# A change to a kernel

A Trainium2 kernel in Tile for eight cores. Each change is traced through the code before it is run; then its result is given, and at the end why.

## The inputs

From the reference program:

~~~python
kernel_name = 'mk_adj_preln_d1_adj_r2_c908dc'
_drawn_inputs = setup_float32
def setup_float32(seed: int=0):
    np.random.seed(seed)
    _w = jnp.asarray
    def _rec_inputs():
        import jax
        import jax.numpy as jnp
        _gk = jax.random.key(0)
        x = -8.776e-05 + 1 * jax.random.normal(jax.random.fold_in(_gk, 1), (10000, 128), jnp.float32)
        _a = jax.random.bernoulli(jax.random.fold_in(_gk, 2), 0.0002, (10000, 10000))
        _a = jnp.logical_or(_a, jnp.eye(10000, dtype=bool))
        _af = _a.astype(jnp.float32)
        _af = _af * jax.random.uniform(jax.random.fold_in(_gk, 3), (10000, 10000), jnp.float32, 0.05, 1)
        adj = _af
        return (x, adj)
    x, adj = _rec_inputs()
    def _L0_gnn_setup():
        import jax, jax.numpy as jnp
        import numpy as np
        N_USER = 10000
        N_ITEM = 10000
        HID = 128
        key = jax.random.key(0)
        k1, k2, k3, k4, k5, k6, k7 = jax.random.split(key, 7)
        scale = 1.0 / np.sqrt(HID)
        return {'user_feat': jax.random.normal(k1, (N_USER, HID), dtype=jnp.float32), 'item_feat': jax.random.normal(k2, (N_ITEM, HID), dtype=jnp.float32), 'adj': jax.random.uniform(k3, (N_USER, N_ITEM), dtype=jnp.float32), 'W_item': jax.random.uniform(k4, (HID, HID), dtype=jnp.float32, minval=-scale, maxval=scale), 'b_item': jax.random.uniform(k5, (HID,), dtype=jnp.float32, minval=-scale, maxval=scale), 'W_user': jax.random.uniform(k6, (HID, HID), dtype=jnp.float32, minval=-scale, maxval=scale), 'b_user': jax.random.uniform(k7, (HID,), dtype=jnp.float32, minval=-scale, maxval=scale)}
    _L0_gnn_all = _L0_gnn_setup()
    _L0_gnn_in = {k: v for k, v in _L0_gnn_all.items() if k in ('item_feat', 'W_item', 'b_item', 'W_user', 'b_user')}
    del _L0_gnn_all
    return {'x': x, 'adj': adj, 'L0_gnn_item_feat': _L0_gnn_in['item_feat'], 'L0_gnn_W_item': _L0_gnn_in['W_item'], 'L0_gnn_b_item': _L0_gnn_in['b_item'], 'L0_gnn_W_user': _L0_gnn_in['W_user'], 'L0_gnn_b_user': _L0_gnn_in['b_user']}
def setup_float32(seed=0):
    import zlib
    import numpy as np
    out = dict(_drawn_inputs(seed))
    spreads = {}
    factors = {}
    for name, (base, spread) in spreads.items():
        noise = np.random.default_rng([zlib.crc32(name.encode()), seed]).standard_normal(out[name].shape)
        drawn = base * np.exp(spread * noise) if base else spread * noise
        out[name] = jnp.asarray(drawn.astype(out[name].dtype))
    for name, factor in factors.items():
        out[name] = (out[name] * factor).astype(out[name].dtype)
    return out
def setup_inputs():
    return {k: jnp.asarray(v).astype(jnp.bfloat16) for k, v in setup_float32(0).items()}
~~~

## The kernel

This version passes the check below.

~~~python
from concourse import bass, mybir, masks
BF = mybir.dt.bfloat16
F32 = mybir.dt.float32
U32 = mybir.dt.uint32
AF = mybir.ActivationFunctionType
OP = mybir.AluOpType
GROUP = [list(range(8))]
def input_shard_spec():
    rows = (("core_a", "core_b", "hbm"), None)
    return {"adj": rows, "x": rows}
def kernel(tc, ins, outs):
    nc = tc.nc
    adj, x, out = ins["adj"], ins["x"], outs[0]
    feat = ins["L0_gnn_item_feat"]
    R = 1250
    NT = 10
    P = 128
    NQ = 40
    pid = nc.sync.partition_id()
    q0 = nc.s_assert_within(nc.sync.snap(5 * pid - (pid // 7)), 0, 34)
    with (
        tc.sbuf_pool(name="const", bufs=1) as cp,
        tc.sbuf_pool(name="nat", bufs=3) as natp,
        tc.sbuf_pool(name="tr", bufs=2) as trp,
        tc.sbuf_pool(name="wk", bufs=2) as wk,
        tc.psum_pool(name="ps", bufs=2) as psp,
        tc.psum_pool(name="pso", bufs=3) as pso,
    ):
        fl = cp.tile([P, 12, P], BF, name="fl")
        nc.gpsimd.memset(fl[:, 10:12, :], 0.0)
        fgrp = feat[:, :]
        for a in range(4):
            src = fgrp[bass.ds(q0 * 64 + 2500 * a, 320), :].rearrange("(q c e) f -> c q (e f)", q=5, c=32, e=2)
            nc.sync.dma_start(out=fl[32 * a:32 * a + 32, 0:10, :].rearrange("p (q e) f -> p q (e f)", e=2), in_=src)
            nc.sync.dma_start(
                out=fl[32 * a:32 * a + 2, 10:12, :].rearrange("p e f -> p (e f)"),
                in_=feat[2500 * a + 2496:2500 * a + 2500, :].rearrange("(c e) f -> c (e f)", e=2),
            )
        wi = cp.tile([P, P], BF, name="wi")
        wu = cp.tile([P, P], BF, name="wu")
        bi = cp.tile([1, P], BF, name="bi")
        bu = cp.tile([1, P], BF, name="bu")
        nc.scalar.dma_start(out=wi[:], in_=ins["L0_gnn_W_item"][:, :])
        nc.scalar.dma_start(out=wu[:], in_=ins["L0_gnn_W_user"][:, :])
        nc.scalar.dma_start(out=bi[:], in_=ins["L0_gnn_b_item"][:].rearrange("(o f) -> o f", o=1))
        nc.scalar.dma_start(out=bu[:], in_=ins["L0_gnn_b_user"][:].rearrange("(o f) -> o f", o=1))
        xs = cp.tile([P, NT, P], BF, name="xs")
        nc.gpsimd.memset(xs[:, NT - 1, :], 0.0)
        nc.scalar.dma_start(out=xs[:, 0:9, :], in_=x[0:1152, :].rearrange("(t p) f -> p t f", p=P))
        nc.scalar.dma_start(out=xs[0:98, 9, :], in_=x[1152:1250, :])
        ident = cp.tile([P, P], BF, name="ident")
        masks.make_identity(nc, ident[:])
        ones = cp.tile([1, P], BF, name="ones")
        nc.gpsimd.memset(ones[:], 1.0)
        tmask = cp.tile([1, 4, 32], BF, name="tmask")
        nc.gpsimd.memset(tmask[:], 0.0)
        nc.gpsimd.memset(tmask[:, :, 0:2], 1.0)
        eps = cp.tile([P, 1], F32, name="eps")
        nc.gpsimd.memset(eps[:], 1e-5)
        wT = cp.tile([P, 2, P], BF, name="wT")
        pw = psp.tile([P, 4, P], BF, name="ptr")
        nc.tensor.transpose(pw[:, 0, :], wi[:], ident[:])
        nc.tensor.transpose(pw[:, 1, :], wu[:], ident[:])
        nc.scalar.copy(wT[:], pw[:, 0:2, :])
        hl = cp.tile([P, 12, P], BF, name="hl")
        fT = cp.tile([P, 12, P], BF, name="fT")
        for g in range(3):
            pt = psp.tile([P, 4, P], BF, name="ptr")
            for k in range(4):
                nc.tensor.transpose(pt[:, k, :], fl[:, 4 * g + k, :], ident[:])
            nc.scalar.copy(fT[:, 4 * g:4 * g + 4, :], pt[:])
        for g in range(3):
            ph = psp.tile([P, 4, P], F32, name="ph")
            for k in range(4):
                u = 4 * g + k
                lb = tmask[:].rearrange("o a c -> o (a c)") if u >= 10 else ones[:]
                nc.tensor.matmul(ph[:, k, :], lhsT=lb, rhs=bi[:], start=True, stop=False)
                nc.tensor.matmul(ph[:, k, :], lhsT=fT[:, u, :], rhs=wT[:, 0, :], start=False, stop=True)
            nc.scalar.copy(hl[:, 4 * g:4 * g + 4, :], ph[:])
        hs = cp.tile([P, 8, 10 * P], BF, name="hs")
        with tc.collective(replica_groups=GROUP, shared_outs=[hs[:]], sems=1) as cc:
            (recv,) = cc.sems
            inc = cc.remote_dma_broadcast_einops(
                hs[:], hl[:, 0:10, :].rearrange("p u f -> p (u f)"), remote_sem=recv, repeat="R p f -> S p R f")
            cc.wait_inc(recv, inc, acquire=[hs[:]])
        def hblk(q, e):
            if q == 39:
                return hl[:, 10 + e, :]
            r, i = (q // 5, q % 5) if q < 35 else (7, q - 34)
            return hs[:, r, (2 * i + e) * P:(2 * i + e + 1) * P]
        uT = cp.tile([P, NT, P], BF, name="uT")
        st = cp.tile([P, NT, 6], F32, name="st")
        mv = cp.tile([P, NT, 2], F32, name="mv")
        for t in range(NT):
            nc.vector.bn_stats(st[:, t, :], xs[:, t, :])
        for t in range(NT):
            nc.vector.bn_aggr(mv[:, t, :], st[:, t, :])
        rstd = cp.tile([P, NT], F32, name="rstd")
        nmr = cp.tile([P, NT], F32, name="nmr")
        nc.scalar.activation(rstd[:], mv[:, :, 1], AF.Sqrt, bias=eps[:], scale=1.0)
        nc.vector.reciprocal(rstd[:], rstd[:])
        nc.vector.scalar_tensor_tensor(nmr[:], mv[:, :, 0], -1.0, rstd[:], OP.mult, OP.mult)
        un = cp.tile([P, NT, P], BF, name="un")
        for t in range(NT):
            nc.scalar.activation(un[:, t, :], xs[:, t, :], AF.Relu, bias=nmr[:, t:t + 1], scale=rstd[:, t:t + 1])
        for t0 in range(0, NT, 4):
            n = min(4, NT - t0)
            pt = psp.tile([P, 4, P], BF, name="ptr")
            for k in range(n):
                nc.tensor.transpose(pt[:, k, :], un[:, t0 + k, :], ident[:])
            nc.scalar.copy(uT[:, t0:t0 + n, :], pt[:, 0:n, :])
        osb = cp.tile([P, NT, P], BF, name="osb")
        for t in range(NT):
            nat = natp.tile([P, 4, 2560], BF, name="nat")
            nb = 4 if t < NT - 1 else 3
            for a in range(4):
                src = adj[t * P:t * P + 32 * nb, 2500 * a:2500 * a + 2500].rearrange("(n r) f -> r n f", r=32)
                nc.sync.dma_start(out=nat[32 * a:32 * a + 32, 0:nb, 0:2500], in_=src)
            nc.gpsimd.memset(nat[:, 0:nb, 2500:2560], 0.0)
            if nb == 3:
                nc.gpsimd.memset(nat[:, 3, :], 0.0)
                for a in range(4):
                    nc.sync.dma_start(out=nat[32 * a:32 * a + 2, 3, 0:2500], in_=adj[1248:1250, 2500 * a:2500 * a + 2500])
            tr = trp.tile([P, NQ, 4, 64], BF, name="tr")
            for b in range(4):
                nc.vector.transpose(tr[:, :, b, :].bitcast(U32), nat[:, b, :].bitcast(U32).rearrange("p (q r) -> p q r", r=32))
            po = pso.tile([P, P], F32, name="po")
            nc.tensor.matmul(po[:], lhsT=ones[:], rhs=bu[:], start=True, stop=False)
            nc.tensor.matmul(po[:], lhsT=uT[:, t, :], rhs=wT[:, 1, :], start=False, stop=False)
            for q in range(NQ):
                trv = tr[:, q, :, :].rearrange("p b (r e) -> p (b r) e", e=2)
                for e in range(2):
                    nc.tensor.matmul(po[:], lhsT=trv[:, :, e], rhs=hblk(q, e), start=False, stop=(q == NQ - 1 and e == 1))
            nc.vector.scalar_tensor_tensor(osb[:, t, :], po[:], 0.0, xs[:, t, :], OP.max, OP.add)
        every = cp.tile([P, 8, NT * P], BF, name="every")
        with tc.collective(replica_groups=GROUP, shared_outs=[every[:]], sems=1) as cc:
            (recv,) = cc.sems
            inc = cc.remote_dma_broadcast_einops(
                every[:], osb[:].rearrange("p t f -> p (t f)"), remote_sem=recv, repeat="R p f -> S p R f")
            cc.wait_inc(recv, inc, acquire=[every[:]])
        for r in range(8):
            ev = every[:, r, :].rearrange("p (t f) -> p t f", f=P)
            nc.sync.dma_start(out=out[r * R:r * R + 1152, :].rearrange("(t p) f -> p t f", p=P), in_=ev[:, 0:9, :])
            nc.scalar.dma_start(out=out[r * R + 1152:r * R + 1250, :], in_=ev[0:98, 9, :])
~~~

## The check

Each version is built for the chip and then run in the instruction-level simulator with its race detector on. The run must end, and the outputs must be finite and agree with the reference within bounds. A version can fail by a data race, a semaphore race, a deadlock, NaN or inf, wrong values, a read of memory that it has not written, or a refusal by the build. The simulator fills memory that was never written with NaN and refuses most reads of bytes that still belong to an earlier tile. Tile gives a tile its slot at its first write; tiles of one tag take their slots in the order in which the code first writes them, while other ready work may be reordered; a deadlock over slots is found when the kernel is built.

## Change 1, to the kernel above

~~~diff
--- before.py
+++ after.py
@@ -1,144 +1,189 @@
 from concourse import bass, mybir, masks
+from concourse.libnrt import CoreAddress, get_dma_mask_from_physical
+from concourse.replica_groups import logical_to_physical_core_id
 BF = mybir.dt.bfloat16
 F32 = mybir.dt.float32
 U32 = mybir.dt.uint32
 AF = mybir.ActivationFunctionType
 OP = mybir.AluOpType
 GROUP = [list(range(8))]
+P = 128
+R = 1250
+NT = 10
+NQ = 40
+HQ = 20
 def input_shard_spec():
     rows = (("core_a", "core_b", "hbm"), None)
     return {"adj": rows, "x": rows}
+def peer(arm, rank):
+    phys = logical_to_physical_core_id(arm.logical - arm.logical % 8 + rank, arm.node_id_4)
+    to = CoreAddress.from_physical(phys)
+    same = phys == arm.pa.phys
+    return to, (0xFFFF if same else get_dma_mask_from_physical(arm.pa.phys, phys))
 def kernel(tc, ins, outs):
     nc = tc.nc
     adj, x, out = ins["adj"], ins["x"], outs[0]
     feat = ins["L0_gnn_item_feat"]
-    R = 1250
-    NT = 10
-    P = 128
-    NQ = 40
-    pid = nc.sync.partition_id()
-    q0 = nc.s_assert_within(nc.sync.snap(5 * pid - (pid // 7)), 0, 34)
+    pid = nc.scalar.partition_id()
+    q0 = nc.s_assert_within(nc.scalar.snap(5 * pid - (pid // 7)), 0, 34,
+                            skip_runtime_bounds_check_because="partition_id is in range(8)")
     with (
         tc.sbuf_pool(name="const", bufs=1) as cp,
-        tc.sbuf_pool(name="nat", bufs=3) as natp,
-        tc.sbuf_pool(name="tr", bufs=2) as trp,
+        tc.sbuf_pool(name="nat", bufs=6) as natp,
+        tc.sbuf_pool(name="tr", bufs=6) as trp,
         tc.sbuf_pool(name="wk", bufs=2) as wk,
         tc.psum_pool(name="ps", bufs=2) as psp,
         tc.psum_pool(name="pso", bufs=3) as pso,
     ):
         fl = cp.tile([P, 12, P], BF, name="fl")
         nc.gpsimd.memset(fl[:, 10:12, :], 0.0)
-        fgrp = feat[:, :]
         for a in range(4):
-            src = fgrp[bass.ds(q0 * 64 + 2500 * a, 320), :].rearrange("(q c e) f -> c q (e f)", q=5, c=32, e=2)
-            nc.sync.dma_start(out=fl[32 * a:32 * a + 32, 0:10, :].rearrange("p (q e) f -> p q (e f)", e=2), in_=src)
-            nc.sync.dma_start(
+            src = feat[bass.ds(q0 * 64 + 2500 * a, 320), :].rearrange("(q c e) f -> c q (e f)", q=5, c=32, e=2)
+            nc.scalar.dma_start(out=fl[32 * a:32 * a + 32, 0:10, :].rearrange("p (q e) f -> p q (e f)", e=2), in_=src)
+        for a in range(4):
+            nc.scalar.dma_start(
                 out=fl[32 * a:32 * a + 2, 10:12, :].rearrange("p e f -> p (e f)"),
                 in_=feat[2500 * a + 2496:2500 * a + 2500, :].rearrange("(c e) f -> c (e f)", e=2),
             )
         wi = cp.tile([P, P], BF, name="wi")
         wu = cp.tile([P, P], BF, name="wu")
-        bi = cp.tile([1, P], BF, name="bi")
-        bu = cp.tile([1, P], BF, name="bu")
-        nc.scalar.dma_start(out=wi[:], in_=ins["L0_gnn_W_item"][:, :])
-        nc.scalar.dma_start(out=wu[:], in_=ins["L0_gnn_W_user"][:, :])
-        nc.scalar.dma_start(out=bi[:], in_=ins["L0_gnn_b_item"][:].rearrange("(o f) -> o f", o=1))
-        nc.scalar.dma_start(out=bu[:], in_=ins["L0_gnn_b_user"][:].rearrange("(o f) -> o f", o=1))
+        bias = cp.tile([P, 2, P], BF, name="bias")
+        nc.gpsimd.memset(bias[:], 0.0)
+        nc.sync.dma_start(out=wi[:], in_=ins["L0_gnn_W_item"][:, :])
+        nc.sync.dma_start(out=wu[:], in_=ins["L0_gnn_W_user"][:, :])
+        nc.sync.dma_start(out=bias[0:1, 0, :], in_=ins["L0_gnn_b_item"][:].rearrange("(o f) -> o f", o=1))
+        nc.sync.dma_start(out=bias[0:1, 1, :], in_=ins["L0_gnn_b_user"][:].rearrange("(o f) -> o f", o=1))
         xs = cp.tile([P, NT, P], BF, name="xs")
-        nc.gpsimd.memset(xs[:, NT - 1, :], 0.0)
-        nc.scalar.dma_start(out=xs[:, 0:9, :], in_=x[0:1152, :].rearrange("(t p) f -> p t f", p=P))
-        nc.scalar.dma_start(out=xs[0:98, 9, :], in_=x[1152:1250, :])
+        nc.gpsimd.memset(xs[:, 8:10, :], 0.0)
         ident = cp.tile([P, P], BF, name="ident")
         masks.make_identity(nc, ident[:])
-        ones = cp.tile([1, P], BF, name="ones")
-        nc.gpsimd.memset(ones[:], 1.0)
-        tmask = cp.tile([1, 4, 32], BF, name="tmask")
+        ones = cp.tile([P, P], BF, name="ones")
+        nc.gpsimd.memset(ones[:], 0.0)
+        nc.gpsimd.memset(ones[0:1, :], 1.0)
+        tmask = cp.tile([P, 4, 32], BF, name="tmask")
         nc.gpsimd.memset(tmask[:], 0.0)
-        nc.gpsimd.memset(tmask[:, :, 0:2], 1.0)
-        eps = cp.tile([P, 1], F32, name="eps")
-        nc.gpsimd.memset(eps[:], 1e-5)
+        nc.gpsimd.memset(tmask[0:1, :, 0:2], 1.0)
         wT = cp.tile([P, 2, P], BF, name="wT")
         pw = psp.tile([P, 4, P], BF, name="ptr")
         nc.tensor.transpose(pw[:, 0, :], wi[:], ident[:])
         nc.tensor.transpose(pw[:, 1, :], wu[:], ident[:])
-        nc.scalar.copy(wT[:], pw[:, 0:2, :])
+        nc.vector.tensor_copy(wT[:], pw[:, 0:2, :])
         hl = cp.tile([P, 12, P], BF, name="hl")
         fT = cp.tile([P, 12, P], BF, name="fT")
         for g in range(3):
             pt = psp.tile([P, 4, P], BF, name="ptr")
             for k in range(4):
                 nc.tensor.transpose(pt[:, k, :], fl[:, 4 * g + k, :], ident[:])
-            nc.scalar.copy(fT[:, 4 * g:4 * g + 4, :], pt[:])
+            nc.vector.tensor_copy(fT[:, 4 * g:4 * g + 4, :], pt[:])
         for g in range(3):
             ph = psp.tile([P, 4, P], F32, name="ph")
             for k in range(4):
                 u = 4 * g + k
                 lb = tmask[:].rearrange("o a c -> o (a c)") if u >= 10 else ones[:]
-                nc.tensor.matmul(ph[:, k, :], lhsT=lb, rhs=bi[:], start=True, stop=False)
+                nc.tensor.matmul(ph[:, k, :], lhsT=lb, rhs=bias[:, 0, :], start=True, stop=False)
                 nc.tensor.matmul(ph[:, k, :], lhsT=fT[:, u, :], rhs=wT[:, 0, :], start=False, stop=True)
             nc.scalar.copy(hl[:, 4 * g:4 * g + 4, :], ph[:])
         hs = cp.tile([P, 8, 10 * P], BF, name="hs")
-        with tc.collective(replica_groups=GROUP, shared_outs=[hs[:]], sems=1) as cc:
-            (recv,) = cc.sems
-            inc = cc.remote_dma_broadcast_einops(
-                hs[:], hl[:, 0:10, :].rearrange("p u f -> p (u f)"), remote_sem=recv, repeat="R p f -> S p R f")
-            cc.wait_inc(recv, inc, acquire=[hs[:]])
+        every = cp.tile([P, 7, 5, 2 * P], BF, name="every")
+        osb = cp.tile([P, NT, P], BF, name="osb")
         def hblk(q, e):
             if q == 39:
                 return hl[:, 10 + e, :]
             r, i = (q // 5, q % 5) if q < 35 else (7, q - 34)
             return hs[:, r, (2 * i + e) * P:(2 * i + e + 1) * P]
-        uT = cp.tile([P, NT, P], BF, name="uT")
-        st = cp.tile([P, NT, 6], F32, name="st")
-        mv = cp.tile([P, NT, 2], F32, name="mv")
-        for t in range(NT):
-            nc.vector.bn_stats(st[:, t, :], xs[:, t, :])
-        for t in range(NT):
-            nc.vector.bn_aggr(mv[:, t, :], st[:, t, :])
-        rstd = cp.tile([P, NT], F32, name="rstd")
-        nmr = cp.tile([P, NT], F32, name="nmr")
-        nc.scalar.activation(rstd[:], mv[:, :, 1], AF.Sqrt, bias=eps[:], scale=1.0)
-        nc.vector.reciprocal(rstd[:], rstd[:])
-        nc.vector.scalar_tensor_tensor(nmr[:], mv[:, :, 0], -1.0, rstd[:], OP.mult, OP.mult)
-        un = cp.tile([P, NT, P], BF, name="un")
-        for t in range(NT):
-            nc.scalar.activation(un[:, t, :], xs[:, t, :], AF.Relu, bias=nmr[:, t:t + 1], scale=rstd[:, t:t + 1])
-        for t0 in range(0, NT, 4):
-            n = min(4, NT - t0)
-            pt = psp.tile([P, 4, P], BF, name="ptr")
-            for k in range(n):
-                nc.tensor.transpose(pt[:, k, :], un[:, t0 + k, :], ident[:])
-            nc.scalar.copy(uT[:, t0:t0 + n, :], pt[:, 0:n, :])
-        osb = cp.tile([P, NT, P], BF, name="osb")
-        for t in range(NT):
-            nat = natp.tile([P, 4, 2560], BF, name="nat")
-            nb = 4 if t < NT - 1 else 3
-            for a in range(4):
-                src = adj[t * P:t * P + 32 * nb, 2500 * a:2500 * a + 2500].rearrange("(n r) f -> r n f", r=32)
-                nc.sync.dma_start(out=nat[32 * a:32 * a + 32, 0:nb, 0:2500], in_=src)
-            nc.gpsimd.memset(nat[:, 0:nb, 2500:2560], 0.0)
-            if nb == 3:
-                nc.gpsimd.memset(nat[:, 3, :], 0.0)
-                for a in range(4):
-                    nc.sync.dma_start(out=nat[32 * a:32 * a + 2, 3, 0:2500], in_=adj[1248:1250, 2500 * a:2500 * a + 2500])
-            tr = trp.tile([P, NQ, 4, 64], BF, name="tr")
-            for b in range(4):
-                nc.vector.transpose(tr[:, :, b, :].bitcast(U32), nat[:, b, :].bitcast(U32).rearrange("p (q r) -> p q r", r=32))
-            po = pso.tile([P, P], F32, name="po")
-            nc.tensor.matmul(po[:], lhsT=ones[:], rhs=bu[:], start=True, stop=False)
-            nc.tensor.matmul(po[:], lhsT=uT[:, t, :], rhs=wT[:, 1, :], start=False, stop=False)
-            for q in range(NQ):
-                trv = tr[:, q, :, :].rearrange("p b (r e) -> p (b r) e", e=2)
-                for e in range(2):
-                    nc.tensor.matmul(po[:], lhsT=trv[:, :, e], rhs=hblk(q, e), start=False, stop=(q == NQ - 1 and e == 1))
-            nc.vector.scalar_tensor_tensor(osb[:, t, :], po[:], 0.0, xs[:, t, :], OP.max, OP.add)
-        every = cp.tile([P, 8, NT * P], BF, name="every")
-        with tc.collective(replica_groups=GROUP, shared_outs=[every[:]], sems=1) as cc:
-            (recv,) = cc.sems
-            inc = cc.remote_dma_broadcast_einops(
-                every[:], osb[:].rearrange("p t f -> p (t f)"), remote_sem=recv, repeat="R p f -> S p R f")
-            cc.wait_inc(recv, inc, acquire=[every[:]])
-        for r in range(8):
-            ev = every[:, r, :].rearrange("p (t f) -> p t f", f=P)
-            nc.sync.dma_start(out=out[r * R:r * R + 1152, :].rearrange("(t p) f -> p t f", p=P), in_=ev[:, 0:9, :])
-            nc.scalar.dma_start(out=out[r * R + 1152:r * R + 1250, :], in_=ev[0:98, 9, :])
+        with tc.collective(replica_groups=GROUP, shared_outs=[hs[:], every[:]], sems=6) as cc:
+            for arm in tc.SwitchCoreId([mybir.EngineType.Pool], n=128):
+                me = arm.logical % 8
+                far_mask, near, far = 0, [], []
+                src = hl[:, 0:10, :].rearrange("p u f -> p (u f)")
+                for r in range(8):
+                    to, m = peer(arm, r)
+                    d = bass.Dst(hs[:, me, :], rid=to.rid, pnc=to.pnc, write_sem=cc.sems[0].sem)
+                    if m == 0xFFFF:
+                        near.append(d)
+                    else:
+                        far.append(d)
+                        far_mask = m
+                cc.remote_dma_fused([
+                    bass.RemoteDMATransfer(dma_engine_mask=0xFFFF ^ far_mask, srcs=[src], dsts=near),
+                    bass.RemoteDMATransfer(dma_engine_mask=far_mask, srcs=[src], dsts=far),
+                ])
+            cc.wait_inc(cc.sems[0], 64, acquire=[hs[:]])
+            nc.sync.dma_start(out=xs[:, 0:8, :].rearrange("p (s e) f -> p s (e f)", e=2),
+                              in_=x[0:1024, :].rearrange("(s p e) f -> p s (e f)", p=P, e=2))
+            nc.sync.dma_start(out=xs[0:113, 8:10, :].rearrange("p e f -> p (e f)"),
+                              in_=x[1024:1250, :].rearrange("(p e) f -> p (e f)", e=2))
+            uT = cp.tile([P, NT, P], BF, name="uT")
+            st = cp.tile([P, NT, 6], F32, name="st")
+            mv = cp.tile([P, NT, 2], F32, name="mv")
+            for t in range(NT):
+                nc.vector.bn_stats(st[:, t, :], xs[:, t, :])
+            for t in range(NT):
+                nc.vector.bn_aggr(mv[:, t, :], st[:, t, :])
+            rstd = cp.tile([P, NT], F32, name="rstd")
+            nc.gpsimd.tensor_scalar(rstd[:], mv[:, :, 1], 1e-5, -0.5, OP.add, OP.pow)
+            un = cp.tile([P, NT, P], BF, name="un")
+            for t in range(NT):
+                nc.vector.tensor_scalar(un[:, t, :], xs[:, t, :], mv[:, t, 0:1], rstd[:, t:t + 1], OP.subtract, OP.mult)
+            for t0 in range(0, NT, 4):
+                n = min(4, NT - t0)
+                pt = psp.tile([P, 4, P], BF, name="ptr")
+                for k in range(n):
+                    nc.tensor.transpose(pt[:, k, :], un[:, t0 + k, :], ident[:])
+                nc.scalar.activation(uT[:, t0:t0 + n, :], pt[:, 0:n, :], AF.Relu)
+            for t in range(NT):
+                s, eo = t // 2, t % 2
+                rows = adj[256 * s:256 * s + 256, :] if s < 4 else adj[1024:1250, :]
+                rows = rows.rearrange("(m e) j -> e m j", e=2)[eo]
+                po = pso.tile([P, P], F32, name="po")
+                nc.tensor.matmul(po[:], lhsT=ones[:], rhs=bias[:, 1, :], start=True, stop=False)
+                nc.tensor.matmul(po[:], lhsT=uT[:, t, :], rhs=wT[:, 1, :], start=False, stop=False)
+                for hf in range(2):
+                    nat = natp.tile([P, 4, 64 * HQ], BF, name="nat")
+                    w = 1280 if hf == 0 else 1220
+                    if hf == 1:
+                        nc.gpsimd.memset(nat[:, :, 1220:1280], 0.0)
+                    if s == 4:
+                        nc.gpsimd.memset(nat[:, 3, 0:w], 0.0)
+                    for a in range(4):
+                        c0 = 2500 * a + 1280 * hf
+                        nb = 4 if s < 4 else 3
+                        nc.sync.dma_start(
+                            out=nat[32 * a:32 * a + 32, 0:nb, 0:w],
+                            in_=rows[0:32 * nb, c0:c0 + w].rearrange("(b r) j -> r b j", r=32))
+                        if s == 4:
+                            nc.sync.dma_start(out=nat[32 * a:32 * a + 17, 3, 0:w], in_=rows[96:113, c0:c0 + w])
+                    tr = trp.tile([P, HQ, 4, 64], BF, name="tr")
+                    nc.vector.transpose(
+                        tr[:].bitcast(U32).rearrange("p q b r -> p b q r"),
+                        nat[:].bitcast(U32).rearrange("p b (q r) -> p b q r", r=32))
+                    for ql in range(HQ):
+                        q = hf * HQ + ql
+                        trv = tr[:, ql, :, :].rearrange("p b (r e) -> p (b r) e", e=2)
+                        for e in range(2):
+                            nc.tensor.matmul(po[:], lhsT=trv[:, :, e], rhs=hblk(q, e), start=False,
+                                             stop=(q == NQ - 1 and e == 1))
+                rl = wk.tile([P, P], F32, name="rl")
+                nc.scalar.activation(rl[:], po[:], AF.Relu)
+                nc.gpsimd.tensor_tensor(osb[:, t, :], rl[:], xs[:, t, :], OP.add)
+                if eo == 1:
+                    sem = cc.sems[1 + s]
+                    for arm in tc.SwitchCoreId([mybir.EngineType.Pool], n=128):
+                        me = arm.logical % 8
+                        if me == 0:
+                            total = sum(bin(peer(arm, r)[1]).count("1") for r in range(1, 8))
+                            cc.wait_inc(sem, total, acquire=[every[:, :, s, :]])
+                        else:
+                            to, m = peer(arm, 0)
+                            cc.remote_dma(every[:, me - 1, s, :], osb[:, t - 1:t + 1, :].rearrange("p e f -> p (e f)"),
+                                          remote_sem=sem, pid=to.pnc, routing_id=to.rid, dma_engine_mask=m)
+                    n = P if s < 4 else 113
+                    nr = 2 * n
+                    r0 = 256 * s
+                    nc.scalar.dma_start(
+                        out=out[r0:r0 + nr, :].rearrange("(p e) f -> p (e f)", e=2),
+                        in_=osb[0:n, t - 1:t + 1, :].rearrange("p e f -> p (e f)"), cond=pid < 1)
+                    dst = out[R:, :].rearrange("(k i) f -> i k f", k=7)[r0:r0 + nr]
+                    nc.scalar.dma_start(
+                        out=dst.rearrange("(p e) k f -> p k (e f)", e=2),
+                        in_=every[0:n, :, s, :], cond=pid < 1)
~~~

### Trace

1. The diff, hunk by hunk.
 - Imports, module constants and `peer` are added; `peer` returns a core address and an engine mask.
 - `pid` and `q0` move to the scalar queue. Pools become `nat` bufs=6 and `tr` bufs=6.
 - `fl` loads move to scalar; weights move to sync. `bi`/`bu` become `bias` [128,2,128].
 - `xs` becomes row-pair ordered and is loaded inside the collective. `ones` and `tmask` grow to 128 partitions; `eps` goes.
 - PSUM copies of `pw` and `pt` go to VectorE.
 - One collective has `shared_outs=[hs, every]` and six semaphores; the first exchange is `remote_dma_fused` with a wait of 64.
 - LayerNorm uses a GpSimd `pow`, a VectorE `tensor_scalar`, then Relu on the transposed tile.
 - The main loop uses half-width `nat`/`tr`, an `rl` tile and a GpSimd add.
 - The gather goes to core 0 per slab `s`, with predicated stores to `out`.

2. Space. `nat` is 4·1280·2 = 10240 B, six slots 61440. `tr` is 20·4·64·2 = 10240 B, six slots 61440. `hs` is 20480, `every` 7·5·256·2 = 17920, `fl`, `hl` and `fT` 9216 together, and `xs`, `osb`, `uT`, `un` 10240; small tiles add under 4 KiB and `rl` 1024. The sum is near 184 KiB in bytes/1000, well below the roughly 208 KiB usable on the Trainium skill's SBUF page. PSUM: `ptr` 2, `ph` 2, `po` 3, seven of eight banks.

3. Bias rows. The contraction now spans 128 partitions. `ones` is zeroed, then row 0 set to 1; `bias` is zeroed, then row 0 is loaded by two DMAs. The sum is 1·bias[0] plus 127 zero products. `tmask[0:1, :, 0:2]` keeps ones at columns 32a and 32a+1 only. Every byte is written before the matmul reads it, under tracked tiles.

4. Does `xs` still match `adj`? `x[0:1024]` with `(s p e)` puts row 256s+2p+e at `xs[p, 2s+e]`. For t=0, `rows` is row 2m; t=5 has s=2, eo=1: row 512+2m+1; t=9 has s=4, eo=1: row 1024+2m+1, m<113. The same map holds in both. `xs[:, 8:10, :]` is zeroed before the 113-partition load, so its tail is defined; t 0 to 7 are covered by all 128 partitions.

5. `nat` coverage. hf=0, s<4: four DMAs write 32 partitions × 4 × 1280, the whole tile. hf=1: width 1220 plus memset 1220:1280. s=4: memset block 3 over `0:w`, DMAs for blocks 0 to 2 with 96 rows, then 17 rows (96 to 112) into block 3. The column slice ends at 2500a+1280+1220 = 2500a+2500, in bounds. No byte stays unwritten.

6. Transpose. Input [128,4,20,32] U32, output [128,20,4,32] permuted to the same shape, so `tr[32a+c, q, b, r]` takes `nat[32a+r, b, 32q+c]`. `trv[:, :, e]` has M index 32b+r = m and K index (a,c), column 2500a+64q+2c+e with q = 20hf+ql. `hl` holds feature row 2500a+64q+2c+e at the same partition. q=39 uses 4 real columns, c=0,1; zero elsewhere. Is the four-dimensional pattern legal? It is partition plus three free dims, within the 4-D layout the SBUF page describes. The operand is SBUF to SBUF and 32×32 blocked.

7. LayerNorm. Var+1e-5 is positive even on padded rows, so `pow` with -0.5 is finite. GpSimd reads `mv` in SBUF only. `un` is (x-mean)·rstd; Relu after a transpose equals Relu before. `scalar.activation` reads PSUM `po`, and the GpSimd add uses the SBUF copy `rl`, so GpSimd never touches PSUM, which the PSUM page forbids.

8. Is 64 right for `cc.sems[0]`? Each sender uses `far_mask` for far and its complement for near. With n far engines and four near plus four far senders, the count is 4(16-n)+4n = 64 for any n; with n = 8 it is 8·8 = 64 for any split. The mask values are not printed. One wait on this semaphore, and no second stream adds to it, so a partial count cannot stand for another transfer. `hs[:, me, :]` slots are disjoint by sender, and `hblk` uses the same rank index.

9. Gather. Slab s uses its own `cc.sems[1+s]`. Core 0 expects the sum of mask popcounts over ranks 1 to 7; each sender uses its mask toward core 0. Equality needs the count to be symmetric in direction; the helper is not printed. Destinations `every[:, me-1, s, :]` are disjoint. Sources `osb[:, t-1:t+1, :]` are all written by t odd, on 128 partitions, and never rewritten.

10. Could Pool block in a cycle? Core 0's Pool waits for slab 0 before its later memsets and adds. Other cores' slab 0 needs `hs`, which core 0 sent before any slab wait, and needs nothing later from core 0. For s=4 the same. `nat` slots rotate through completed transposes, `tr` through completed matmuls. No cycle appears.

11. Stores. The scalar DMA reads `every[0:n, :, s, :]` after `wait_inc(... acquire=[every[:, :, s, :]])`, in the switch that precedes it; the acquire makes Tile order the read. On cores 1 to 7 nothing fills `every`, but `cond=pid<1` disables the read. Destination: `out[1250:]` split k=7 gives row 1250(k+1)+256s+2p+e, matching rank k+1. The last slab covers 1024 to 1249. Core 0's own rows are 0 to 1249.

12. Does writing `out` only on core 0 matter? Earlier all cores wrote complete copies. The page does not print which core's output the check takes; nothing printed shows a defect.

13. Accumulation in `po`: start only on the bias matmul, stop at q=39, e=1; each `po` owns a bank, so no other `first_mm` clears its bits.

14. Weighing. No certain fault was found. The riskiest new access is core 0's read of `every` filled by seven remote cores, closed by `cc.wait_inc(sem, total, acquire=[every[:, :, s, :]])` with a semaphore per slab. Residual doubt lies with unprinted engine masks and output collection. The forecast is a pass.

Verdict before the run: it passes the check (chance of passing: 75 in 100).

### Result

The version was refused by the build.

~~~text
AssertionError: tensor_scalar on nc.gpsimd: op0=add and op1=pow must each be one of bypass, add, subtract, mult, max, min, is_equal, is_gt, is_ge, is_le, is_lt, the Pool engine's TENSOR_SCALAR op set (neuron-cc: NCC_IXCG966 "Instruction engine check failed (Pool)"; a bit-vector op pair is a Vector-engine-only form there, NCC_IBIR766). not_equal and the bit-vector ops run on nc.vector.tensor_scalar; divide, pow, mod and abs_max on neither engine's tensor_scalar
~~~

## Trying a fix

The build refuses `nc.gpsimd.tensor_scalar(rstd[:], mv[:, :, 1], 1e-5, -0.5, OP.add, OP.pow)`, the line with which the change replaced the square root and reciprocal. The message names op0=add and op1=pow. The first is in Pool's printed TENSOR_SCALAR set and the second is not. Step 7 asked only whether the power is finite. The message adds that `pow` runs on neither engine's tensor_scalar, so moving the line to `nc.vector` would not help. The repair has to give (var + 1e-5)^-0.5 in `rstd` from allowed instructions. The unchanged kernel's pair does so: a Sqrt activation with `eps` as bias, then `nc.vector.reciprocal`. The change also deleted `eps`, so to reuse this pair as written it must return. The other tensor_scalar, on `nc.vector`, uses subtract and mult, and the GpSimd tensor_tensor uses add; neither uses `pow`.

~~~diff
--- before.py
+++ after.py
@@ -122,5 +122,8 @@
                 nc.vector.bn_aggr(mv[:, t, :], st[:, t, :])
             rstd = cp.tile([P, NT], F32, name="rstd")
-            nc.gpsimd.tensor_scalar(rstd[:], mv[:, :, 1], 1e-5, -0.5, OP.add, OP.pow)
+            eps = cp.tile([P, 1], F32, name="eps")
+            nc.gpsimd.memset(eps[:], 1e-5)
+            nc.scalar.activation(rstd[:], mv[:, :, 1], AF.Sqrt, bias=eps[:], scale=1.0)
+            nc.vector.reciprocal(rstd[:], rstd[:])
             un = cp.tile([P, NT, P], BF, name="un")
             for t in range(NT):
~~~

The same Sqrt and reciprocal passed in the kernel above, on the same shapes. `eps` is written before its only read and adds 4 bytes per partition of data, so space stays far from the limit. Padded rows have variance 0 and give a finite result. The remaining risk is a second fault hidden by the early refusal: the fused send's count of 64, the mask popcounts of the gather, or the predicated stores on core 0. Chance of passing: 72 in 100.

The patched version passed the check.

The run confirms that the Sqrt and reciprocal pair cures the fault for the check and that no second fault stood behind the refusal; the patched version was not run on a chip. It gives up the change's single GpSimd instruction for `rstd` and keeps the rest. No other place needs mending. The cause says "Step 7 asked only whether the power is finite", but that step also checked that GpSimd reads `mv` in SBUF.

## Why change 1 failed

The deciding rule is the builder's own: each ALU op of a `tensor_scalar` on `nc.gpsimd` must be in the Pool engine's set, and this is asserted while the kernel is being built. Shapes, data and the positive variance play no part. Before the change these lines were protected because they asked for no power: `AF.Sqrt` ran on ScalarE with the `eps` tile as its bias, and VectorE took the reciprocal.

On a chip. The build refuses this version, so no program exists and nothing reaches a chip.

The trace in hindsight. Step 7 went wrong. It took up the `pow` call and checked that the result is finite and that `mv` lies in SBUF, but assumed that the Pool engine's `tensor_scalar` accepts `OP.pow` at all. The printed diff showed the warning sign: a Sqrt and reciprocal pair replaced by a single GpSimd op that the passing code used nowhere.

Step 10 was also false in its reasoning: `cc.wait_inc` only declares a count here and does not hold Pool, so core 0's later memsets and adds are not behind it. The absence of a cycle there does not rest on the argument given.

Step 2 mislabels its sum: about 184,000 bytes per partition is about 180 KiB, not 184 KiB. Its conclusion stands: 61440 + 61440 + 20480 + 17920 + 9216 + 10240 is 180736 bytes, and the small tiles fit. The patched version keeps the layout and adds the small `eps` tile, whose data takes four bytes per partition.

To carry over. When a change folds a ScalarE Sqrt and a VectorE reciprocal into one `tensor_scalar` on GpSimd, check each ALU op against that engine's accepted set before its numerics: by the message, pow, divide, mod and abs_max are accepted in `tensor_scalar` on neither engine.
